# A change to a kernel

A Trainium2 kernel in raw Bass. Each change is traced through the code before it is run; then its result is given, and at the end why.

## The inputs

From the reference program:

~~~python
kernel_name = 'mk_perceiver_d2_seqx_r8_da69f1'
~~~

The reference program's inputs, by name, type and shape:

~~~text
x: float32 [2, 128, 128]
ctx_1024: float32 [2, 2048, 128]
mask_Bx1xSxS2_ff0: float32 [2, 1, 128, 2048]
L0_xattn_wq: float32 [128, 16, 8]
L0_xattn_wk: float32 [128, 16, 8]
L0_xattn_wv: float32 [128, 16, 8]
L0_xattn_wo: float32 [16, 8, 128]
L0_attn_W_dq: float32 [64, 128]
L0_attn_W_uq: float32 [128, 64]
L0_attn_W_dkv: float32 [64, 128]
L0_attn_W_uk: float32 [128, 64]
L0_attn_W_uv: float32 [128, 64]
L0_attn_W_o: float32 [128, 128]
L0_ffn_W: float32 [8, 128, 128]
L0_ffn_b: float32 [8, 128]
L0_ffn_logits: float32 [8]
L0_ffn_u: float32 [8]
L1_xattn_Wq: float32 [128, 128]
L1_xattn_Wk: float32 [128, 128]
L1_xattn_Wv: float32 [128, 128]
L1_xattn_Wo: float32 [128, 128]
L1_xattn_bo: float32 [128]
L1_attn_attn_w: float32 [384, 128]
L1_attn_attn_b: float32 [384]
L1_attn_out_w: float32 [128, 128]
L1_attn_out_b: float32 [128]
L1_ffn_router_weight: float32 [16, 128]
L1_ffn_e_bias: float32 [16]
L1_ffn_gate_w: float32 [16, 64, 128]
L1_ffn_up_w: float32 [16, 64, 128]
L1_ffn_down_w: float32 [16, 128, 64]
L1_ffn_sh_gate_w: float32 [128, 128]
L1_ffn_sh_up_w: float32 [128, 128]
L1_ffn_sh_down_w: float32 [128, 128]
~~~

## The kernel

This version passes the check below. Parts that the changes do not touch are left out, as marked.

~~~python
from contextlib import ExitStack
import numpy as np
import concourse.bass as bass
from concourse import mybir
F32 = mybir.dt.float32
BF16 = mybir.dt.bfloat16
U16 = mybir.dt.uint16
U32 = mybir.dt.uint32
I32 = mybir.dt.int32
ALU = mybir.AluOpType
ACT = mybir.ActivationFunctionType
AX = mybir.AxisListType
P = 128
B = 2
H = 16
HD = P // H
SK = 2048
# ... lines 18 to 20 left out
PARTS = 3
SLOTS = [(0, 0), (0, 1), (0, 2), (1, 0), (1, 1), (2, 0)]
K_TIMES = [sum(kp == part for kp, _ in SLOTS) for part in range(PARTS)]
K_LOADS = 2 * PARTS
HR = len(SLOTS) * HD
HOFF = 64
VW = HD + 1
VP = 32
# ... lines 29 to 31 left out
E = 16
FB = E * 64 // P
FB1 = FB + 1
GROUPS = 4
SCALE = float(HD) ** -0.5
BIG = 3.0e38
BIGHALF = 2.0e38
EPS = 1e-5
ROUTED_SCALE = 2.5
PK_A = dict(x=0, wk0=256, ident=384, wq0=512, wv0=640, wo0=768)
# ... lines 42 to 49 stand in the diff
PK_R_W = 544
# ... lines 51 to 58 stand in the diff
        sems = {}
        def S(name):
            if name not in sems:
                sems[name] = ctx.enter_context(nc.semaphore(name))
            return sems[name]
        bank = ctx.enter_context(nc.psum_tensor("bank", [P, 8, 512], F32))
        kscr = nc.dram_tensor("k_scratch", (2, B, PARTS, H, HD, SK), BF16, kind="Internal").ap()
        wA = sb("wA", [P, PK_A_W])
        wB = sb("wB", [P, PK_B_W])
        wC = sb("wC", [64, PK_C_W])
        wR = sb("wR", [1, PK_R_W])
        wM = sb("wM", [P, PK_M_W])
        ctxT_s = sb("ctxT_s", [P, B * SK])
        mask_s = sb("mask_s", [P, B, SK])
# ... lines 73 to 78 stand in the diff
        kpair = [sb(f"kpair{i}", [P, SK], BF16) for i in range(U)]
        q_rows = sb("q_rows", [P, NP, B * P], BF16)
        q_rest = sb("q_rest", [P, B * P])
        q_parts = sb("q_parts", [P, PARTS, B * P], BF16)
# ... lines 83 to 88 left out
        o_rec = sb("o_rec", [P, B, H])
# ... lines 90 to 100 left out
        xnT = sb("xnT", [P, B * P])
        dead_v = v_all[0][:, :, :, :, :].rearrange("p b k h w -> p (b k h w)")
        kexp = dead_v[:, 0:B * 4 * P].rearrange("p (b j k) -> p b j k", b=B, j=4)
# ... lines 104 to 112 stand in the diff
        w_g = sb("w_g", [P, P])
        w_gT = sb("w_gT", [P, P])
# ... lines 115 to 120 left out
        wsel = sb("wsel", [P, P])
        bsel = sb("bsel", [P, P])
# ... lines 123 to 129 stand in the diff
        r_six = sb("r_six", [P, B * GROUPS, 6])
        r_gs = sb("r_gs", [P, B, 8])
# ... lines 132 to 141 left out
        comb_parts = sb("comb_parts", [P, B, PARTS, E], BF16)
        combT = sb("combT", [PARTS * E, B * P], BF16)
# ... lines 144 to 150 stand in the diff
            return wB[:, PK_B[k]:PK_B[k] + w]
        def C_(k):
# ... lines 153 to 155 left out
        ident = A_("ident")
        ones_row = R_("ones")
        sel_o = B_("sel_o", 18)
        WK = [A_("wk0"), B_("wk1")]
        WV = [A_("wv0"), B_("wv1")]
        WQ = [A_("wq0"), B_("wq1")]
        WO = [A_("wo0"), B_("wo1")]
        def heads_ps(b):
            return bank[:, 7 - b, 256:256 + H * 9].rearrange("p (h c) -> p h c", c=9)
# ... lines 165 to 172 left out
        def _(sp):
            sp.dma_start(wA[:, 0:PK_A1_W], packA[:, 0:PK_A1_W]).then_inc(S("in_A"), 16)
            sp.dma_start(ctxT_s[:, 0:1024], ctxT[:, 0:1024]).then_inc(S("in_ctx0"), 16)
            sp.dma_start(wA[:, PK_A1_W:PK_A_W], packA[:, PK_A1_W:PK_A_W]).then_inc(S("in_A2"), 16)
            sp.dma_start(ctxT_s[:, 1024:2048], ctxT[:, 1024:2048]).then_inc(S("in_ctx1"), 16)
            sp.dma_start(selq[:, :].bitcast(U16), selq_d).then_inc(S("in_selq"), 16)
            for b in range(B):
                sp.dma_start(mask_s[:, b, :], mask[b, 0, :, :]).then_inc(S(f"in_mask{b}"), 16)
# ... lines 181 to 183 left out
            def store_k(l, b, half):
                sp.wait_ge(S("k_low"), 8 * l + 4 * b + 2 * half + 2)
# ... lines 186 to 189 left out
            def load_k(l, p, b, u):
                for a in range(2):
                    row = a * HOFF
                    for kp in range(PARTS):
# ... lines 194 to 196 left out
                        sp.dma_start(kpair[u][row:row + times * HD, :], src).then_inc(S(f"k_loaded{u}"), 16)
                        row += times * HD
            def cross_k(l, n):
                if n % NP == 0:
                    sp.wait_ge(S(f"k_stored{n // NP}"), 16 * 2 * PARTS * (l + 1))
                if l or n >= U:
                    sp.wait_ge(S("b_done"), 8 * (NN * l + n - U + 1))
                elif n == 0:
                    sp.wait_ge(S("k_ones"), U)
# ... lines 206 to 210 left out
            sp.dma_start(wB[:, :], packB).then_inc(S("in_B"), 16)
# ... lines 212 to 216 left out
            sp.dma_start(biases[:, :, :].rearrange("p k d -> p (k d)"),
                         packR[0:1, PK_R["bo1"]:PK_R["bo1"] + 3 * P].to_broadcast([P, 3 * P])).then_inc(S("in_bias"), 16)
            sp.dma_start(wC[:, :], packC).then_inc(S("in_C"), 16)
            for n in range(8, NN):
# ... lines 221 to 226 stand in the diff
            sp.dma_start(bsel[:, :], ffnb[bass.ds(idx, 1), :].to_broadcast([P, P])).then_inc(S("in_sel"), 16)
            for half in range(2):
# ... lines 229 to 236 left out
            sp.wait_ge(S("y_ready"), 2)
            sp.dma_start(out.rearrange("b t d -> t b d"), x).then_inc(S("out_done"), 16)
            sp.wait_ge(S("out_done"), 16)
# ... lines 240 to 245 stand in the diff
            def norm(ph):
                pool.wait_ge(S(f"{ph}_var"), 1)
                pool.tensor_tensor(y0[:, :], ve[:, :], mhalf[:, :], ALU.pow).then_inc(S(f"{ph}_y0"), 1)
            def prep_k(l, c):
                pool.wait_ge(S("k_mid"), 4 * l + c + 1)
                cols = slice(c * 512, (c + 1) * 512)
                pool.tensor_tensor(kparts[:, 2, cols], k_rest[c][:, :], kparts[:, 1, cols], ALU.subtract) \
                    .then_inc(S("k_low"), 1)
            def split_k(l, i):
                cols = slice((4 + i) * 512, (5 + i) * 512)
                done = 3 * (4 * l + i)
                pool.wait_ge(S("k_staged"), 4 * l + i + 1)
                pool.wait_ge(S("k_low"), 8 * l + 4 + i)
                if l and i == 0:
                    pool.wait_ge(S("k_stored1"), 16 * 2 * PARTS)
                pool.tensor_copy(kparts[:, 0, cols], s_sb[:, i, :]).then_inc(S("k_pool"), 1)
                pool.wait_ge(S("k_pool"), done + 1)
                pool.tensor_tensor(k_rest[i][:, :], s_sb[:, i, :], kparts[:, 0, cols], ALU.subtract) \
                    .then_inc(S("k_pool"), 1)
                pool.wait_ge(S("k_pool"), done + 2)
                pool.tensor_copy(kparts[:, 1, cols], k_rest[i][:, :]).then_inc(S("k_pool"), 1)
                pool.wait_ge(S("k_pool"), done + 3)
                pool.tensor_tensor(kparts[:, 2, cols], k_rest[i][:, :], kparts[:, 1, cols], ALU.subtract) \
                    .then_inc(S("k_low"), 1)
            def cross(l):
                g0 = NN * l
                for n in range(NN):
# ... lines 273 to 278 left out
                    pool.wait_ge(S("m_high"), g + 1)
                    pool.tensor_tensor(m3[:, :, HR + 1], negm[n % 2][:, :], m3[:, :, HR], ALU.subtract) \
# ... lines 281 to 304 stand in the diff
            pool.tensor_copy(ident_b[:, :], ident).then_inc(S("idents"), 1)
            for c in range(4):
# ... lines 307 to 311 left out
            pool.wait_ge(S("pv_done"), 4 * NN)
            pool.memset(v32, 0.0).then_inc(S("v32_zero"), 1)
# ... lines 314 to 325 stand in the diff
                pool.wait_ge(S("f_weight"), f // 2 + 1)
                pool.tensor_tensor(f_h[:, f, :], f_h[:, f, :], f_c[:, f, :], ALU.mult).then_inc(S("f_scaled"), 1)
        @block.scalar
        def _(act):
            act.dma_start(wR[:, :], packR).then_inc(S("in_R"), 16)
            chain = [0]
            def link(ins):
                chain[0] += 1
                ins.then_inc(S("act_link"), 1)
                act.wait_ge(S("act_link"), chain[0])
            def copy(dst, src, scale=1.0):
                return act.activation(dst, src, ACT.Copy, scale=scale)
            def prep_k(l, c):
                act.wait_ge(S("k_proj"), 4 * l + c + 1)
                if l and c == 0:
                    act.wait_ge(S("k_stored0"), 16 * 2 * PARTS)
                copy(kparts[:, 0, c * 512:(c + 1) * 512], bank[:, k_bank(l, c), :]).then_inc(S("k_high"), 1)
            def stage_k(l, i):
                act.wait_ge(S("k_ramp"), 4 * l + i + 1)
                copy(s_sb[:, i, :], bank[:, RAMP_BANK[i], :]).then_inc(S("k_staged"), 1)
            def prep_v(l, c):
                act.wait_ge(S("v_proj"), 4 * l + c + 1)
                copy(v_all[l][:, 0, c * 4:c * 4 + 4, :, 0:HD],
                     bank[:, v_bank(l, c), :].rearrange("p (k h d) -> p k h d", k=4, h=H)).then_inc(S("v_copied"), 1)
            def side_v(l, i):
                act.wait_ge(S("v_side"), 8 * l + i + 1)
                copy(v_all[l][:, 1, 2 * i:2 * i + 2, :, 0:HD],
                     bank[:, 6, 256:512].rearrange("p (k h d) -> p k h d", k=2, h=H)).then_inc(S("v_sided"), 1)
            def norm(ph):
                act.wait_ge(S(f"{ph}_xnTp"), 1)
                copy(xnT[:, :], bank[:, 0, 0:256]).then_inc(S(f"{ph}_xnT"), 1)
            def query(l):
                act.wait_ge(S("q_proj"), l + 1)
                copy(q_parts[:, 0, :], bank[:, 1, 0:256], SCALE).then_inc(S("q_high"), 1)
            def cross(l):
# ... lines 361 to 365 left out
                def put_qe(n):
                    act.wait_ge(S("qe_rows"), g0 + n + 1)
                    copy(q_exp[n % 2][:, :], bank[:, 6, 0:P]).then_inc(S("qe_put"), 1)
                def take_o(n):
                    act.wait_ge(S("pv_done"), 4 * (g0 + n + 1))
                    copy(o_sb[n % 2][:, :], bank[:, 7, 0:P]).then_inc(S("o_taken"), 1)
                def exp_unit(n, j):
# ... lines 373 to 375 left out
                    act.activation(probs[:, j % 4, :], bank[:, 4 + j % 2, :], ACT.Exp).then_inc(S("exp_done"), 1)
# ... lines 377 to 392 left out
                            prep_k(1, k1_after[n, j])
                take_o(NN - 1)
# ... lines 395 to 429 stand in the diff
            act.wait_ge(S("in_R"), 16)
            link(act.activation(gum[:, 0:8], R_("u", 8), ACT.Ln))
            act.activation(gum[:, 8:16], gum[:, 0:8], ACT.Ln, scale=-1.0).then_inc(S("gum_ln"), 1)
            act.wait_ge(S("gum_shift"), 1)
            act.activation(gum[:, 24:32], gum[:, 16:24], ACT.Exp).then_inc(S("gum_exp"), 1)
# ... lines 435 to 441 left out
            for c in range(4):
                prep_v(0, c)
            act.wait_ge(S("gum_lse"), 1)
            act.activation(gum[:, 62:63], gum[:, 33:34], ACT.Exp, scale=-1.0)
            act.wait_ge(S("in_mask1"), 16)
            act.activation(s_sb[:, 0:4, :].rearrange("p w n -> p (w n)"), mask_s[:, 1, :], ACT.Abs,
                           accum_out=flag_f[:, 1:2]).then_inc(S("mask1_sum"), 1)
# ... lines 449 to 463 left out
            act.activation(r_e[:, :, :], bank[:, 1, 0:2 * E].rearrange("p (b e) -> p b e", b=B),
                           ACT.Exp, scale=-1.0).then_inc(S("r_exp"), 1)
            def tanh(f):
                act.wait_ge(S("f_done"), f + 1)
                act.activation(f_t[:, f, :], bank[:, 3 + f % 4, 0:256], ACT.Tanh, scale=0.5) \
# ... lines 469 to 472 left out
            copy(combT[:, :], bank[0:PARTS * E, 2, 0:256]).then_inc(S("combT"), 1)
            for f in range(4, FB1):
                tanh(f)
                if f - 4 < FB // 2:
                    act.wait_ge(S("rep_done"), f - 3)
                    copy(f_c[:, 2 * f - 8:2 * f - 6, :], bank[:, r_bank(f - 4), :].rearrange("p (i t) -> p i t", i=2)) \
                        .then_inc(S("f_weight"), 1)
        @block.vector
        def _(dve):
            chain = [0]
            def link(ins):
                chain[0] += 1
                ins.then_inc(S("dve_link"), 1)
                dve.wait_ge(S("dve_link"), chain[0])
            V = nc.vector
# ... lines 488 to 494 stand in the diff
            dve.wait_ge(S("set_up"), 1)
            def fold(step):
# ... lines 497 to 506 left out
            def norm(ph, before=None, after=None):
# ... lines 508 to 513 left out
                V.tensor_scalar(ve[:, :], mv[:, :, 1], EPS, None, ALU.add).then_inc(S(f"{ph}_var"), 1)
# ... lines 515 to 520 left out
                for b in range(B):
                    V.tensor_scalar(xn[:, b, :], x[:, b, :], mv[:, b, 0:1], rstd[:, b:b + 1],
                                    ALU.subtract, ALU.mult).then_inc(S(f"{ph}_xn"), 1)
# ... lines 524 to 540 left out
            def cross(l):
# ... lines 542 to 550 left out
                def negate(n):
# ... lines 552 to 554 left out
                    V.tensor_reduce(negm[n % 2][:, :], mx[n % 2][:, :, :].rearrange("p w a -> p a w"), AX.X, ALU.max,
                                    negate=True).then_inc(S("neg_done"), 1)
                def divide():
                    dve.wait_ge(S("o_heads"), g0 + NN)
                    for b in range(B):
                        V.reciprocal(o_rec[:, b, :], heads_ps(b)[:, :, HD]).then_inc(S("o_rec"), 1)
# ... lines 561 to 569 left out
                for w in range(2):
                    maxima(1, w)
                    if w == 0:
                        negate(0)
                for n in range(NN):
# ... lines 575 to 580 left out
                    if n + 1 < NN:
                        negate(n + 1)
# ... lines 583 to 590 left out
                for b in range(B):
                    dve.wait_ge(S("o_out"), 2 * l + b + 1)
# ... lines 593 to 638 stand in the diff
                else:
                    dve.wait_ge(S("att_out"), 1)
                    link(V.tensor_tensor(x[:, :, :], bank[:, 4, 0:256].rearrange("p (b d) -> p b d", b=B), x[:, :, :],
                                         ALU.add))
            dve.wait_ge(S("in_R"), 16)
            link(V.tensor_reduce(gum[:, 34:35], R_("logits", 8), AX.X, ALU.max))
            V.tensor_scalar(gum[:, 16:24], R_("logits", 8), gum[:, 34:35], None, ALU.subtract) \
                .then_inc(S("gum_shift"), 1)
            def gum_sum():
                dve.wait_ge(S("gum_exp"), 1)
                V.tensor_reduce(gum[:, 32:33], gum[:, 24:32], AX.X, ALU.add).then_inc(S("gum_sum"), 1)
# ... lines 650 to 655 left out
            link(V.tensor_scalar(gum[:, 36:44], gum[:, 16:24], gum[:, 33:34], None, ALU.subtract))
            dve.wait_ge(S("in_mask0"), 16)
            V.tensor_scalar(s_sb[:, 4:8, :].rearrange("p w n -> p (w n)"), mask_s[:, 0, :], 0.0, None, ALU.not_equal,
                            ALU.add, accum_out=flag_f[:, 0:1])
            dve.wait_ge(S("mask1_sum"), 1)
            V.tensor_scalar(flag_f[:, 2:3], flag_f[:, 1:2], 0.0, None, ALU.not_equal).then_inc(S("flag_rows"), 1)
            dve.wait_ge(S("gum_ln"), 1)
            link(V.tensor_tensor(gum[:, 44:52], gum[:, 36:44], gum[:, 8:16], ALU.subtract))
            dve.wait_ge(S("flag_sum"), 1)
# ... lines 665 to 668 left out
            def add_bias(bias, ready):
                ready()
                link(V.tensor_tensor(x[:, :, :], x[:, :, :], bias.unsqueeze(1).to_broadcast([P, B, P]), ALU.add))
# ... lines 672 to 681 left out
            link(V.tensor_tensor(x[:, :, :], bank[:, 1, 0:256].rearrange("p (b d) -> p b d", b=B), x[:, :, :], ALU.add))
            norm("n3")
# ... lines 684 to 689 stand in the diff
            dve.wait_ge(S("r_exp"), 1)
            link(V.tensor_scalar(r_e[:, :, :], r_e[:, :, :], 1.0, None, ALU.add))
            link(V.reciprocal(r_sc[:, :, :], r_e[:, :, :]))
            link(V.tensor_tensor(r_scb[:, :, :], r_sc[:, :, :],
                                 bank[:, 1, 64:64 + E].unsqueeze(1).to_broadcast([P, B, E]), ALU.add))
            g4 = r_scb[:, :, :].rearrange("p b (g k) -> p (b g) k", k=4)
            V.tensor_tensor(r_six[:, :, 0:3], g4[:, :, 0:3], g4[:, :, 1:4], ALU.add)
            V.tensor_tensor(r_six[:, :, 3:5], g4[:, :, 0:2], g4[:, :, 2:4], ALU.add)
            link(V.tensor_tensor(r_six[:, :, 5:6], g4[:, :, 0:1], g4[:, :, 3:4], ALU.add))
            link(V.tensor_reduce(r_gs[:, :, 0:4], r_six[:, :, :].rearrange("p (b g) s -> p b g s", b=B), AX.X, ALU.max))
# ... lines 700 to 703 left out
            for b in range(B):
                last = V.match_replace(r_mr[:, b, :], r_top[:, b, :], r_gs[:, b, :], BIG)
            link(last)
            link(V.tensor_scalar(r_gm[:, :, :], r_mr[:, :, :], BIGHALF, None, ALU.is_ge))
            link(V.tensor_tensor(r_msk[:, :, :].rearrange("p b (g k) -> p b g k", k=4),
                                 r_scb[:, :, :].rearrange("p b (g k) -> p b g k", k=4),
                                 r_gm[:, :, 0:4].unsqueeze(3).to_broadcast([P, B, GROUPS, 4]), ALU.mult))
# ... lines 711 to 731 left out
            for f in range(FB1 + 1):
                if f < FB1:
# ... lines 734 to 736 left out
                    V.scalar_tensor_tensor(f_a[:, f % 2, :], f_t[:, f, :], 1.0, bank[:, 3 + f % 4, 0:256],
                                           ALU.add, ALU.mult).then_inc(S("f_silu"), 1)
# ... lines 739 to 743 left out
            for b in range(B):
                dve.wait_ge(S("down_done"), 1)
                V.tensor_tensor(x[:, b, :], bank[:, b, 0:P], x[:, b, :], ALU.add).then_inc(S("y_ready"), 1)
        @block.tensor
        def _(pe):
            T = nc.tensor
            def mm(out_, lhsT, rhs, start=True, stop=True, **kw):
                return T.matmul(out_, lhsT=lhsT, rhs=rhs, start=start, stop=stop, **kw)
            def prep_k(l, c):
                if l == 0:
                    pe.wait_ge(S(f"in_ctx{c // 2}"), 16)
                mm(bank[:, k_bank(l, c), :], WK[l], ctxT_s[:, c * 512:(c + 1) * 512]).then_inc(S("k_proj"), 1)
            def ramp_k(l, i):
# ... lines 757 to 760 left out
                mm(bank[:, RAMP_BANK[i], :], WK[l], ctxT_s[:, (4 + i) * 512:(5 + i) * 512]).then_inc(S("k_ramp"), 1)
            def v_tile(out_, l, t):
                return mm(out_, ctxT_s[:, t * P:(t + 1) * P], WV[l])
            def prep_v(l, c):
                if c >= 2:
                    pe.wait_ge(S("v_copied"), 4 * l + c - 1)
                for i in range(4):
                    last = v_tile(bank[:, v_bank(l, c), i * P:(i + 1) * P], l, 4 * c + i)
                last.then_inc(S("v_proj"), 1)
# ... lines 770 to 781 left out
            def query(l):
                mm(bank[:, 1, 0:256], WQ[l], xnT[:, :]).then_inc(S("q_proj"), 1)
# ... lines 784 to 792 left out
            def cross(l, masked):
# ... lines 794 to 806 left out
                def a_head(n, w, a):
                    rows, keys = slice(a * HOFF, (a + 1) * HOFF), slice(w * 512, (w + 1) * 512)
# ... lines 809 to 814 left out
                def b_unit(n, j):
                    k, a = j // 2, j % 2
                    rows = slice(a * HOFF, (a + 1) * HOFF)
# ... lines 818 to 886 left out
            def cross_out(l):
# ... lines 888 to 894 left out
                if l == 0:
# ... lines 896 to 898 left out
                    mm(bank[:, 4, P:2 * P], C_("w_uqT"), C_("w_dq"))
                    mm(bank[0:64, 4, 2 * P:3 * P], B_("w_uv", 64), B_("w_oT")).then_inc(S("fold1"), 1)
                pe.wait_ge(S("oT"), l + 1)
                for b in range(B):
                    last = mm(bank[:, 1 + b, 0:P], oT[:, b * P:(b + 1) * P], WO[l])
                    last.then_inc(S("o_out"), 1)
                if l == 0:
                    pe.wait_ge(S("fold1_c"), 1)
                    mm(bank[:, 5, 0:P], C_("w_dkv"), v_eff[:, :])
                    mm(bank[0:64, 5, P:2 * P], B_("w_uk", 64), w_gT[:, :]).then_inc(S("fold2"), 1)
            def self_attention(l):
                wq, wk, wv = (B_("aq"), B_("ak"), B_("av")) if l else (w_g[:, :], wk_eff[:, :], wv_eff[:, :])
                mm(bank[:, 1, 0:256], wq, xnT[:, :]).then_inc(S("q_self"), 1)
                if l == 0:
                    pe.wait_ge(S("fold3_c"), 1)
                mm(bank[:, 2, 0:256], wk, xnT[:, :]).then_inc(S("k_self"), 1)
                if l == 0:
                    pe.wait_ge(S("k_rest1"), 4 + 4)
                for b in range(B):
                    last = mm(bank[:, 3, b * P:(b + 1) * P], xnT[:, b * P:(b + 1) * P], wv)
# ... lines 919 to 964 stand in the diff
                    for b in range(B):
                        last = T.transpose(bank[:, 3, b * P:(b + 1) * P], att[:, b, :], ident)
                    last.then_inc(S("attT_p"), 1)
                    pe.wait_ge(S("attT"), 1)
                    for b in range(B):
                        last = mm(bank[:, 4, b * P:(b + 1) * P], attT[:, b * P:(b + 1) * P], B_("aoT"))
# ... lines 971 to 979 left out
            for c in range(4):
                prep_v(0, c)
            pe.wait_ge(S("q_split"), 1)
            pe.wait_ge(S("k_rest1"), 4)
# ... lines 984 to 991 stand in the diff
            pe.wait_ge(S("idents"), 1)
            entries = pe.value_load(flag_i[0:1, 0:1], min_val=0, max_val=P * B * SK)
# ... lines 994 to 998 left out
            for c in range(2):
                prep_v(1, c)
            pe.wait_ge(S("fold2_c"), 1)
# ... lines 1002 to 1010 stand in the diff
                last = mm(bank[:, 1, b * P:(b + 1) * P], xnT[:, b * P:(b + 1) * P], wsel[:, :])
            last.then_inc(S("ff_out"), 1)
# ... lines 1013 to 1022 left out
            for b in range(B):
                mm(bank[:, 1, b * E:(b + 1) * E], xnT[:, b * P:(b + 1) * P], B_("router", E))
            mm(bank[:, 1, 64:64 + E], ones_row, R_("ebias", E)).then_inc(S("r_logits"), 1)
# ... lines 1026 to 1065 left out
def constants():
    one = np.uint16(0x3F80)
    selq = np.zeros((P, 2, PARTS, P), np.uint16)
    for h in range(H):
        for s, (_, qp) in enumerate(SLOTS):
            for d in range(HD):
                selq[h * HD + d, h // 2 % 2, qp, (h % 2) * HOFF + s * HD + d] = one
    sel_o = np.zeros((P, 2, 9), np.float32)
    for t in range(4):
        for c in range(VW):
            sel_o[t * 32 + c, t // 2, c] = 1.0
    hsel = np.zeros((P, 4), np.float32)
    qsel = np.zeros((P, 4), np.float32)
    for h in range(H):
        hsel[h * HD:(h + 1) * HD, h % 4] = 1.0
        qsel[h * HD:(h + 1) * HD, h // 4] = SCALE
    rep = np.zeros((PARTS, E, FB * P), np.uint16)
# ... lines 1083 to 1094 stand in the diff
                            f["L0_xattn_wv"].reshape(P, P), f["L0_xattn_wo"].reshape(P, P)], axis=1)
    aw = f["L1_attn_attn_w"].reshape(H, 3, HD, P)
    ab = f["L1_attn_attn_b"].reshape(H, 3, HD)
    aq, ak, av = (aw[:, i].reshape(P, P).T for i in range(3))
    bq, bk, bv = (ab[:, i].reshape(P) for i in range(3))
# ... lines 1100 to 1106 stand in the diff
    down = np.concatenate([f["L1_ffn_down_w"].transpose(0, 2, 1).reshape(E * 64, P), f["L1_ffn_sh_down_w"].T], axis=0)
    packM = np.concatenate([f["L1_ffn_gate_w"].reshape(E * 64, P).T, f["L1_ffn_sh_gate_w"].T,
                            f["L1_ffn_up_w"].reshape(E * 64, P).T, f["L1_ffn_sh_up_w"].T,
# ... lines 1110 to 1116 stand in the diff
        a = np.ascontiguousarray(a)
        arrays["in_" + name] = a
        args.append(nc.dram_tensor("in_" + name, a.shape, mybir.dt.from_np(a.dtype), kind="ExternalInput").ap())
    out = nc.dram_tensor("out_0", (B, P, P), F32, kind="ExternalOutput").ap()
    perceiver_kernel(nc, *args, out)
    r = run_bass_kernel_spmd(nc, [arrays], core_ids=[0])
    return r.results[0]["out_0"]
~~~

## The check

Each version is built for the chip and then run in the instruction-level simulator with its race detector on. The run must end, and the outputs must be finite and agree with the reference within bounds. A version can fail by a data race, a semaphore race, a deadlock, NaN or inf, wrong values, a read of memory that it has not written, or a refusal by the build. The simulator fills memory that was never written with NaN and refuses most reads of bytes that still belong to an earlier tile.

## Change 1, to the kernel above

~~~diff
--- before.py
+++ after.py
@@ -42,8 +42,9 @@
 PK_A1_W = 512
 PK_A_W = 896
 PK_B = dict(wk1=0, wv1=128, wq1=256, wo1=384, w_oT=512, w_uv=640, w_uk=704, aq=768, ak=896, av=1024,
-            aoT=1152, router=1280, hsel=1296, qsel=1300, sel_o=1304, bq=1322, bk=1323)
-PK_B_W = 1324
+            aoT=1152, router=1280, hsel=1296, qsel=1300, sel_o=1304, bq=1322, bk=1323,
+            rsel=1324, fill=1328, nfill=1329, upper=1330)
+PK_B_W = 1458
 PK_C = dict(w_dq=0, w_uqT=128, w_dkv=256)
 PK_C_W = 384
 PK_R = dict(u=0, logits=8, bo1=16, bv=144, bout=272, ebias=400, ones=416)
@@ -51,8 +52,12 @@
 PK_M = dict(gate=0, up=1152, down=2304)
 PK_M_W = 3456
 K1_BANK = (0, 1, 2, 3)
-SUB_POOL = (0, 1, 3, 5)
-def perceiver_kernel(nc, packA, packB, packC, packR, packM, ffnW, ffnb, mask, ctxT, selq_d, rep_d, out):
+A_BANK = (4, 5, 6, 7)
+T_BANK = ((0, 1, 2, 3), (4, 1, 2, 3))
+NEG_BANK = (4, 5)
+PV_BANK = (0, 6)
+BACK_BANK = (7, 5)
+def perceiver_kernel(nc, packA, packB, packC, packR, packM, ffnW, ffnb, mask, ctxT, selq_d, rep_d, cm_d, out):
     with ExitStack() as ctx:
         def sb(name, shape, dt=F32):
             return ctx.enter_context(nc.sbuf_tensor(name, shape, dt))
@@ -73,6 +78,7 @@
         selq = sb("selq", [P, 2 * PARTS * P], BF16)
         rep = sb("rep", [PARTS * E, FB * P], BF16)
         ident_b = sb("ident_b", [P, P], BF16)
+        cm = sb("cm", [P, 2, P], BF16)
         kparts = sb("kparts", [P, PARTS, B * SK], BF16)
         k_rest = [sb(f"k_rest{i}", [P, 512]) for i in range(4)]
         v_all = [sb(f"v_all{l}", [P, B, KB, H, VW]) for l in range(2)]
@@ -104,9 +110,16 @@
         qexp = dead_v[:, B * 4 * P + B * H * VP:2 * B * 4 * P + B * H * VP].rearrange("p (b g q) -> p b g q", b=B, g=4)
         v32 = dead_v[:, B * 4 * P:B * 4 * P + B * H * VP].rearrange("p (b h w) -> p b h w", b=B, h=H)
         s_sb = sb("s_sb", [P, 2 * 4, 512])
-        pT = mask_s[:, :, :].rearrange("p b (w n) -> p (b w) n", n=512)
+        wide = mask_s[:, :, :].rearrange("p b (w n) -> p (b w) n", n=512)
         o_flat = sb("o_flat", [P, B, 512])
-        s_mx = sb("s_mx", [P, 8, 4])
+        q_s = sb("q_s", [P, B, P])
+        k_s = sb("k_s", [P, B, P])
+        bq_s = sb("bq_s", [P, 1])
+        s_neg = sb("s_neg", [P, B, P])
+        s_row = sb("s_row", [P, B, 4, P])
+        suf = sb("suf", [P, B, H, VW])
+        e_fill = sb("e_fill", [P, B, H])
+        o_fill = sb("o_fill", [P, B, H, VW])
         s_rec = sb("s_rec", [P, B, H])
         att = sb("att", [P, B, P])
         attT = sb("attT", [P, B * P])
@@ -123,7 +136,8 @@
         biases = sb("biases", [P, 3, P])
         flag_f = sb("flag_f", [P, 3])
         flag_i = sb("flag_i", [1, 1], I32)
-        ones_col = sb("ones_col", [P, 1])
+        ones_sq = sb("ones_sq", [P, P])
+        ones_col = ones_sq[:, 0:1]
         r_e = sb("r_e", [P, B, E])
         r_sc = sb("r_sc", [P, B, E])
         r_scb = sb("r_scb", [P, B, E])
@@ -144,7 +158,7 @@
         f_t = s_sb[:, :, :].rearrange("p w n -> p (w n)")[:, 0:FB1 * 256].rearrange("p (f t) -> p f t", t=256)
         f_h = dead_v[:, 0:FB1 * 256].rearrange("p (f t) -> p f t", t=256)
         f_a = kpair[0][:, :].bitcast(F32)[:, 0:512].rearrange("p (i t) -> p i t", i=2)
-        f_c = pT[:, 0:4, :].rearrange("p w (i t) -> p (w i) t", t=256)
+        f_c = wide[:, 0:4, :].rearrange("p w (i t) -> p (w i) t", t=256)
         def A_(k, w=P):
             return wA[:, PK_A[k]:PK_A[k] + w]
         def B_(k, w=P):
@@ -221,6 +235,7 @@
                 cross_k(0, n)
             sp.dma_start(wM[:, :], packM).then_inc(S("in_M"), 16)
             sp.dma_start(rep[:, :].bitcast(U16), rep_d).then_inc(S("in_M"), 16)
+            sp.dma_start(cm[:, :, :].rearrange("p t k -> p (t k)").bitcast(U16), cm_d).then_inc(S("in_cm"), 16)
             sp.wait_ge(S("idx"), 1)
             idx = sp.value_load(gidx[0:1, 0:1], min_val=0, max_val=7)
             sp.dma_start(wsel[:, :], ffnW[bass.ds(idx, 1), :, :]).then_inc(S("in_sel"), 16)
@@ -240,6 +255,7 @@
         @block.gpsimd
         def _(pool):
             pool.memset(mhalf[:, :], -0.5).then_inc(S("mhalf"), 1)
+            pool.memset(s_neg[:, :, :], 0.0).then_inc(S("neg_zero"), 1)
             two_ones = float(np.array([0x3F80, 0x3F80], np.uint16).view(np.float32)[0])
             for i in range(U):
                 pool.memset(kpair[i][:, :].bitcast(F32), two_ones).then_inc(S("k_ones"), 1)
@@ -281,24 +297,12 @@
                         .then_inc(S("m_rows"), 1)
                     if n < 4:
                         split_k(l, n)
-            def causal(l):
-                for w in range(8):
-                    pool.wait_ge(S("s_copied"), 8 * l + w + 1)
-                    v = s_sb[:, w, :].rearrange("p (h k) -> p h k", h=4)
-                    pool.affine_select(out=v, in_=v, compare_op=ALU.is_ge, fill=(-BIG if l == 0 else -10000.0),
-                                       base=0, pattern=[[0, 4], [-1, P]], channel_multiplier=1) \
-                        .then_inc(S("s_masked"), 1)
-                    if l and w == 2:
-                        pool.wait_ge(S("v32"), 2)
-                        pool.wait_ge(S("in_bias"), 16)
-                        v = v32[:, :, :, 0:HD]
-                        bias = biases[:, 1, :].rearrange("p (h d) -> p h d", h=H).unsqueeze(1)
-                        pool.tensor_tensor(v, v, bias.to_broadcast([P, B, H, HD]), ALU.add).then_inc(S("v_biased"), 1)
-                    if w - 1 in SUB_POOL:
-                        pool.wait_ge(S("s_max"), 8 * l + w)
-                        v = s_sb[:, w - 1, :].rearrange("p (h k) -> p h k", h=4)
-                        pool.tensor_tensor(v, v, s_mx[:, w - 1, :].unsqueeze(2).to_broadcast([P, 4, P]),
-                                           ALU.subtract).then_inc(S("s_sub_pool"), 1)
+            def bias_v():
+                pool.wait_ge(S("v32"), 2)
+                pool.wait_ge(S("in_bias"), 16)
+                v = v32[:, :, :, 0:HD]
+                bias = biases[:, 1, :].rearrange("p (h d) -> p h d", h=H).unsqueeze(1)
+                pool.tensor_tensor(v, v, bias.to_broadcast([P, B, H, HD]), ALU.add).then_inc(S("v_biased"), 1)
             pool.wait_ge(S("mhalf"), 1)
             norm("n0")
             pool.wait_ge(S("in_A"), 16)
@@ -314,12 +318,11 @@
             pool.wait_ge(S("v32_zero"), 1)
             pool.memset(v32[:, :, :, HD:HD + 1], 1.0).then_inc(S("v32_ones"), 1)
             norm("n1")
-            causal(0)
             norm("n2")
             norm("n3")
             cross(1)
             norm("n4")
-            causal(1)
+            bias_v()
             norm("n5")
             for f in range(FB):
                 pool.wait_ge(S("f_inner"), f + 1)
@@ -395,35 +398,45 @@
                 act.wait_ge(S("oT_p"), l + 1)
                 copy(oT[:, :], bank[:, 0, 0:256]).then_inc(S("oT"), 1)
             def self_attention(l):
-                def s_copy(w):
-                    act.wait_ge(S("s_done"), 8 * l + w + 1)
-                    copy(s_sb[:, w, :], bank[:, 4 + w % 4, :]).then_inc(S("s_copied"), 1)
-                def s_exp(w):
-                    done = sum(k in SUB_POOL for k in range(w + 1))
-                    if w in SUB_POOL:
-                        act.wait_ge(S("s_sub_pool"), len(SUB_POOL) * l + done)
-                    else:
-                        act.wait_ge(S("s_sub"), (8 - len(SUB_POOL)) * l + w + 1 - done)
-                    act.activation(s_sb[:, w, :], s_sb[:, w, :], ACT.Exp).then_inc(S("s_exp"), 1)
-                def p_copy(w):
-                    act.wait_ge(S("p_trans"), 8 * l + w + 1)
-                    copy(pT[:, w, :], bank[:, w % 2, :]).then_inc(S("p_copied1"), 1)
-                for w in range(8 + 8):
-                    if w < 8:
-                        s_copy(w)
-                    if w == 1:
-                        act.wait_ge(S("v_self"), l + 1)
-                        act.wait_ge(S("v32_ones"), 1)
-                        copy(v32[:, :, :, 0:HD], bank[:, 3, 0:256].rearrange("p (b h d) -> p b h d", b=B, d=HD)) \
-                            .then_inc(S("v32"), 1)
-                    if 3 <= w < 11:
-                        s_exp(w - 3)
-                    if 5 <= w < 13 and (w - 5) % 2:
-                        p_copy(w - 5)
-                    if w in (10, 13):
-                        b = (w - 5) // 8
-                        act.wait_ge(S("pv_self"), 8 * l + 4 * b + 4)
-                        copy(o_flat[:, b, :], bank[:, 2 + b, :]).then_inc(S("o_flat"), 1)
+                wide_q = bank[:, 1, 0:256].rearrange("p (b q) -> p b q", b=B)
+                wide_k = bank[:, 2, 0:256].rearrange("p (b k) -> p b k", b=B)
+                act.wait_ge(S("k_self"), l + 1)
+                if l:
+                    act.activation(k_s[:, :, :], wide_k, ACT.Identity, bias=B_("bk", 1)).then_inc(S("k_s"), 1)
+                    act.wait_ge(S("bq_s"), 1)
+                    act.activation(q_s[:, :, :], wide_q, ACT.Identity, bias=bq_s[:, :], scale=SCALE).then_inc(S("q_s"), 1)
+                else:
+                    copy(k_s[:, :, :], wide_k).then_inc(S("k_s"), 1)
+                    copy(q_s[:, :, :], wide_q, SCALE).then_inc(S("q_s"), 1)
+                act.wait_ge(S("v_self"), l + 1)
+                act.wait_ge(S("v32_ones"), 1)
+                copy(v32[:, :, :, 0:HD], bank[:, 3, 0:256].rearrange("p (b h d) -> p b h d", b=B, d=HD)) \
+                    .then_inc(S("v32"), 1)
+                if l:
+                    act.wait_ge(S("suf_done"), 1)
+                    copy(suf[:, :, :, :], bank[:, 0, 0:B * H * VW].rearrange("p (b h c) -> p b h c", b=B, c=VW)) \
+                        .then_inc(S("suf"), 1)
+                def exp_fill(b):
+                    act.wait_ge(S("s_neg"), 2 * l + b + 1)
+                    act.activation(e_fill[:, b, :].rearrange("p (g j) -> p g j", g=4),
+                                   s_neg[:, b, :].rearrange("p (g r) -> p g r", g=4)[:, :, 0:4], ACT.Exp,
+                                   bias=B_("fill", 1)).then_inc(S("e_fill"), 1)
+                def exp_group(b, g):
+                    act.wait_ge(S("st_done"), 8 * l + 4 * b + g + 1)
+                    act.activation(s_sb[:, 4 * b + g, :], bank[:, T_BANK[b][g], :], ACT.Exp).then_inc(S("s_exp"), 1)
+                def flat(b):
+                    act.wait_ge(S("pv_self"), 8 * l + 4 * b + 4)
+                    copy(o_flat[:, b, :], bank[:, PV_BANK[b], :]).then_inc(S("o_flat"), 1)
+                if l:
+                    exp_fill(0)
+                for g in range(4):
+                    exp_group(0, g)
+                flat(0)
+                if l:
+                    exp_fill(1)
+                for g in range(4):
+                    exp_group(1, g)
+                flat(1)
                 if l:
                     act.wait_ge(S("attT_p"), 1)
                     copy(attT[:, :], bank[:, 3, 0:256]).then_inc(S("attT"), 1)
@@ -488,7 +501,7 @@
             for i in range(2):
                 V.memset(m_rows[i][:, :], 0.0).then_inc(S("m_zero"), 1)
                 V.memset(v_all[i][:, :, :, :, HD:VW], 1.0).then_inc(S("v_zero"), 1)
-            V.memset(ones_col[:, :], 1.0)
+            V.memset(ones_sq[:, :], 1.0)
             V.memset(r_gs[:, :, :], -BIG)
             V.memset(r_top[:, :, :], BIG)
             V.memset(r_top4[:, :, :], BIG).then_inc(S("set_up"), 1)
@@ -593,46 +606,63 @@
                     last = V.tensor_tensor(x[:, b, :], bank[:, 1 + b, 0:P], x[:, b, :], ALU.add)
                 link(last)
             def self_attention(l, within=None):
-                bk, bq = (B_("bk", 1), B_("bq", 1)) if l else (0.0, 0.0)
-                for b in range(B):
-                    dve.wait_ge(S("q_self"), l + 1)
-                    q = bank[:, 1, b * P:(b + 1) * P].unsqueeze(1).to_broadcast([P, 4, P])
-                    V.scalar_tensor_tensor(qexp[:, b, :, :], q, bq,
-                                           B_("qsel", 4).unsqueeze(2).to_broadcast([P, 4, P]), ALU.add, ALU.mult) \
-                        .then_inc(S("qexp"), 1)
-                    dve.wait_ge(S("k_self"), l + 1)
-                    k = bank[:, 2, b * P:(b + 1) * P].unsqueeze(1).to_broadcast([P, 4, P])
-                    V.scalar_tensor_tensor(kexp[:, b, :, :], k, bk,
-                                           B_("hsel", 4).unsqueeze(2).to_broadcast([P, 4, P]), ALU.add, ALU.mult) \
-                        .then_inc(S("kexp"), 1)
-                def s_max(w):
-                    dve.wait_ge(S("s_masked"), 8 * l + w + 1)
-                    V.tensor_reduce(s_mx[:, w, :], s_sb[:, w, :].rearrange("p (h k) -> p h k", h=4), AX.X, ALU.max) \
-                        .then_inc(S("s_max"), 1)
-                def s_sub(w):
-                    dve.wait_ge(S("s_max"), 8 * l + w + 1)
-                    v = s_sb[:, w, :].rearrange("p (h k) -> p h k", h=4)
-                    V.tensor_tensor(v, v, s_mx[:, w, :].unsqueeze(2).to_broadcast([P, 4, P]), ALU.subtract) \
-                        .then_inc(S("s_sub"), 1)
-                def p_copy(w):
-                    dve.wait_ge(S("p_trans"), 8 * l + w + 1)
-                    V.tensor_copy(pT[:, w, :], bank[:, w % 2, :]).then_inc(S("p_copied0"), 1)
-                for w in range(8 + 4):
-                    if w < 8:
-                        s_max(w)
-                        if w not in SUB_POOL:
-                            s_sub(w)
-                    if w >= 4 and (w - 4) % 2 == 0:
-                        p_copy(w - 4)
-                if within:
-                    within()
-                for b in range(B):
+                heads4 = B_("hsel", 4).unsqueeze(2).to_broadcast([P, 4, P])
+                def expand_k(b):
+                    dve.wait_ge(S("k_s"), l + 1)
+                    V.tensor_tensor(kexp[:, b, :, :], k_s[:, b, :].unsqueeze(1).to_broadcast([P, 4, P]), heads4,
+                                    ALU.mult).then_inc(S("kexp"), 1)
+                def expand_q(b):
+                    dve.wait_ge(S("q_s"), l + 1)
+                    V.tensor_tensor(qexp[:, b, :, :], q_s[:, b, :].unsqueeze(1).to_broadcast([P, 4, P]), heads4,
+                                    ALU.mult).then_inc(S("qexp"), 1)
+                def s_max(b):
+                    dve.wait_ge(S("sa_done"), 2 * l + b + 1)
+                    neg = s_neg[:, b, :].rearrange("p (g r) -> p g r", g=4)[:, :, 0:4]
+                    if l == 0 and b == 0:
+                        dve.wait_ge(S("neg_zero"), 1)
+                    for i in range(2):
+                        last = V.tensor_reduce(neg[:, 2 * i:2 * i + 2, :],
+                                               bank[:, 4 + 2 * i:6 + 2 * i, :].rearrange("p g (j k) -> p g j k", j=4),
+                                               AX.X, ALU.max, negate=True)
+                    if l:
+                        link(last)
+                        last = V.tensor_scalar(neg, neg, B_("nfill", 1), None, ALU.min)
+                    last.then_inc(S("s_neg"), 1)
+                def rows(b):
+                    dve.wait_ge(S("neg_t"), 2 * l + b + 1)
+                    if l:
+                        dve.wait_ge(S("st_done"), 4 * b + 4)
+                    V.tensor_tensor(s_row[:, b, :, :],
+                                    bank[:, NEG_BANK[b], 0:P].unsqueeze(1).to_broadcast([P, 4, P]),
+                                    B_("rsel", 4).unsqueeze(2).to_broadcast([P, 4, P]), ALU.mult) \
+                        .then_inc(S("s_row"), 1)
+                def finish(b):
+                    if l:
+                        dve.wait_ge(S("suf"), 1)
+                        dve.wait_ge(S("e_fill"), b + 1)
+                        link(V.tensor_tensor(o_fill[:, b, :, :], suf[:, b, :, :],
+                                             e_fill[:, b, :].unsqueeze(2).to_broadcast([P, H, VW]), ALU.mult))
                     dve.wait_ge(S("o_back"), 2 * l + b + 1)
-                    o = bank[:, 5 + b, :].rearrange("p (h w) -> p h w", w=VP)
+                    o = bank[:, BACK_BANK[b], :].rearrange("p (h w) -> p h w", w=VP)
+                    if l:
+                        link(V.tensor_tensor(o_fill[:, b, :, :], o_fill[:, b, :, :], o[:, :, 0:VW], ALU.add))
+                        o = o_fill[:, b, :, :]
                     link(V.reciprocal(s_rec[:, b, :], o[:, :, HD]))
                     V.tensor_tensor(att[:, b, :].rearrange("p (h d) -> p h d", h=H), o[:, :, 0:HD],
                                     s_rec[:, b, :].unsqueeze(2).to_broadcast([P, H, HD]), ALU.mult) \
                         .then_inc(S("att"), 1)
+                expand_k(0)
+                expand_q(0)
+                expand_k(1)
+                s_max(0)
+                expand_q(1)
+                rows(0)
+                s_max(1)
+                rows(1)
+                if within:
+                    within()
+                for b in range(B):
+                    finish(b)
                 dve.wait_ge(S("att"), 2 * l + 2)
                 if l == 0:
                     link(V.tensor_tensor(x[:, :, :], att[:, :, :], x[:, :, :], ALU.add))
@@ -684,6 +714,7 @@
             query(1)
             add_bias(biases[:, 0, :], lambda: dve.wait_ge(S("in_bias"), 16))
             cross(1)
+            V.tensor_scalar(bq_s[:, :], B_("bq", 1), SCALE, None, ALU.mult).then_inc(S("bq_s"), 1)
             norm("n4")
             self_attention(1, lambda: add_bias(biases[:, 2, :], lambda: None))
             norm("n5")
@@ -919,46 +950,85 @@
                 last.then_inc(S("v_self"), 1)
                 if l == 0:
                     pe.wait_ge(S("v_copied"), 6)
-                def scores(w):
-                    b, g = w // 4, w % 4
+                    pe.wait_ge(S("in_cm"), 16)
+                def group(g):
+                    return slice(32 * g, 32 * g + 32)
+                def mask(o, t):
+                    mm(o, ident_b[:, :], cm[:, t, :].unsqueeze(1).to_broadcast([P, 4, P]), stop=False)
+                def scores(b):
+                    for g in range(4):
+                        if b and g == 0:
+                            pe.wait_ge(S("s_row"), 2 * l + 1)
+                        mask(bank[:, A_BANK[g], :].rearrange("p (j k) -> p j k", j=4), 0)
+                    pe.wait_ge(S("q_s"), l + 1)
+                    pe.wait_ge(S("kexp"), 2 * l + b + 1)
+                    for g in range(4):
+                        last = mm(bank[:, A_BANK[g], :], q_s[group(g), b, :],
+                                  kexp[group(g), b, :, :].rearrange("p j k -> p (j k)"), start=False)
+                    last.then_inc(S("sa_done"), 1)
+                def turned(b):
+                    if b == 0:
+                        pe.wait_ge(S("kexp"), 2 * l + 2)
+                        pe.wait_ge(S("v32"), l + 1)
+                        if l:
+                            pe.wait_ge(S("suf"), 1)
+                    else:
+                        pe.wait_ge(S("s_neg"), 2 * l + 2)
+                        pe.wait_ge(S("s_exp"), 8 * l + 4)
+                    pe.wait_ge(S("k_s"), l + 1)
+                    for g in range(4):
+                        mask(bank[:, T_BANK[b][g], :].rearrange("p (j k) -> p j k", j=4), 1)
                     pe.wait_ge(S("qexp"), 2 * l + b + 1)
-                    pe.wait_ge(S("kexp"), 2 * l + b + 1)
-                    if w >= 4:
-                        pe.wait_ge(S("s_copied"), 8 * l + w - 3)
-                    mm(bank[:, 4 + w % 4, :], qexp[:, b, g, :],
-                       kexp[:, b, :, :].rearrange("p j k -> p (j k)")).then_inc(S("s_done"), 1)
-                def transposes(w):
-                    pe.wait_ge(S("s_exp"), 8 * l + w + 1)
-                    if w >= 2:
-                        pe.wait_ge(S(f"p_copied{w % 2}"), 4 * l + w // 2)
-                    for h in range(4):
-                        last = T.transpose(bank[:, w % 2, h * P:(h + 1) * P], s_sb[:, w, h * P:(h + 1) * P], ident)
-                    last.then_inc(S("p_trans"), 1)
-                def values(w):
-                    b, g = w // 4, w % 4
-                    pe.wait_ge(S(f"p_copied{w % 2}"), 4 * l + w // 2 + 1)
+                    for g in range(4):
+                        mm(bank[:, T_BANK[b][g], :], k_s[group(g), b, :],
+                           qexp[group(g), b, :, :].rearrange("p j q -> p (j q)"), start=False, stop=False)
+                def neg_rows(b):
+                    pe.wait_ge(S("s_neg"), 2 * l + b + 1)
+                    T.transpose(bank[:, NEG_BANK[b], 0:P], s_neg[:, b, :], ident).then_inc(S("neg_t"), 1)
+                def subtract(b):
+                    pe.wait_ge(S("s_row"), 2 * l + b + 1)
+                    for g in range(4):
+                        mm(bank[:, T_BANK[b][g], :], ones_sq[group(g), :],
+                           s_row[group(g), b, :, :].rearrange("p j q -> p (j q)"), start=False) \
+                            .then_inc(S("st_done"), 1)
+                def values(b, g):
+                    if g == 0 and b == 0:
+                        pe.wait_ge(S("v_biased"), 1) if l else pe.wait_ge(S("v32"), 1)
+                    pe.wait_ge(S("s_exp"), 8 * l + 4 * b + g + 1)
                     for t in range(4):
-                        last = mm(bank[t * 32:(t + 1) * 32, 2 + b, g * P:(g + 1) * P], v32[:, b, 4 * g + t, :],
-                                  pT[:, w, t * P:(t + 1) * P])
+                        last = mm(bank[t * 32:(t + 1) * 32, PV_BANK[b], g * P:(g + 1) * P], v32[:, b, 4 * g + t, :],
+                                  s_sb[:, 4 * b + g, t * P:(t + 1) * P])
                     last.then_inc(S("pv_self"), 1)
                 def back(b):
                     pe.wait_ge(S("o_flat"), 2 * l + b + 1)
+                    if b == 0:
+                        pe.wait_ge(S("s_neg"), 2 * l + 2)
+                    else:
+                        pe.wait_ge(S("s_row"), 2 * l + 2)
                     for g in range(4):
-                        last = T.transpose(bank[:, 5 + b, g * P:(g + 1) * P], o_flat[:, b, g * P:(g + 1) * P], ident)
+                        last = T.transpose(bank[:, BACK_BANK[b], g * P:(g + 1) * P], o_flat[:, b, g * P:(g + 1) * P], ident)
                     last.then_inc(S("o_back"), 1)
-                for w in range(8 + 6):
-                    if w == 0:
-                        for u in range(1):
-                            scores(u)
-                    if w + 1 < 8:
-                        scores(w + 1)
-                    if 4 <= w < 12:
-                        transposes(w - 4)
-                    if w >= 6:
-                        if w == 6:
-                            pe.wait_ge(S("v_biased"), 1) if l else pe.wait_ge(S("v32"), 1)
-                        values(w - 6)
+                scores(0)
+                if l:
+                    pe.wait_ge(S("v_biased"), 1)
+                    for b in range(B):
+                        last = mm(bank[:, 0, b * H * VW:(b + 1) * H * VW].rearrange("p (h c) -> p h c", c=VW),
+                                  B_("upper"), v32[:, b, :, 0:VW])
+                    last.then_inc(S("suf_done"), 1)
+                turned(0)
+                neg_rows(0)
+                scores(1)
+                subtract(0)
+                values(0, 0)
+                values(0, 1)
+                values(0, 2)
+                neg_rows(1)
+                turned(1)
+                values(0, 3)
+                subtract(1)
                 back(0)
+                for g in range(4):
+                    values(1, g)
                 back(1)
                 if l:
                     pe.wait_ge(S("att"), 4)
@@ -984,8 +1054,8 @@
             pe.wait_ge(S("in_selq"), 16)
             place_q()
             pe.wait_ge(S("flag_rows"), 1)
-            mm(bank[0:1, 7, 0:1], flag_f[:, 0:1], ones_col[:, :], stop=False)
-            mm(bank[0:1, 7, 0:1], flag_f[:, 2:3], ones_col[:, :], start=False).then_inc(S("flag_sum"), 1)
+            mm(bank[0:1, 7, 0:1], flag_f[:, 0:1], ones_col, stop=False)
+            mm(bank[0:1, 7, 0:1], flag_f[:, 2:3], ones_col, start=False).then_inc(S("flag_sum"), 1)
             pe.wait_ge(S("flag"), 1)
             pe.wait_ge(S("m_zero"), 2)
             pe.wait_ge(S("v_copied"), 4)
@@ -1002,9 +1072,9 @@
             mm(bank[:, 4, 0:P], C_("w_dkv"), k_effT[:, :]).then_inc(S("fold3"), 1)
             norm("n1")
             self_attention(0)
-            prep_v(1, 2)
             pe.wait_ge(S("att"), 2)
-            prep_v(1, 3)
+            for c in range(2, 4):
+                prep_v(1, c)
             norm("n2")
             pe.wait_ge(S("in_sel"), 32)
             for b in range(B):
@@ -1083,12 +1153,21 @@
     for e in range(E):
         rep[:, e, e * 64:(e + 1) * 64] = one
     rep = rep.reshape(PARTS * E, FB * P)
-    return selq.reshape(P, 2 * PARTS * P), sel_o.reshape(P, 18), hsel, qsel, rep
+    rsel = np.zeros((P, 4), np.float32)
+    for g in range(4):
+        for j in range(4):
+            rsel[32 * g + j, j] = 1.0
+    fill = np.full((P, 1), -10000.0, np.float32)
+    fill[P - 1] = -BIG
+    later = np.arange(P)[:, None] < np.arange(P)[None, :]
+    low = np.uint16(np.float32(-BIG).view(np.uint32) >> 16)
+    cm = np.stack([np.where(later, low, np.uint16(0)), np.where(later.T, low, np.uint16(0))], axis=1).astype(np.uint16)
+    return cm.reshape(P, 2 * P), rsel, fill, later.T.astype(np.float32), selq.reshape(P, 2 * PARTS * P), sel_o.reshape(P, 18), hsel, qsel, rep
 def kernel(**inp):
     import concourse.bacc as bacc
     from concourse.bass_utils import run_bass_kernel_spmd
     f = {k: np.ascontiguousarray(v) for k, v in inp.items()}
-    selq, sel_o, hsel, qsel, rep = constants()
+    cm, rsel, fill, upper, selq, sel_o, hsel, qsel, rep = constants()
     x = f["x"]
     ident = np.eye(P, dtype=np.float32)
     packA = np.concatenate([x[0], x[1], f["L0_xattn_wk"].reshape(P, P), ident, f["L0_xattn_wq"].reshape(P, P),
@@ -1100,7 +1179,7 @@
     packB = np.concatenate([f["L1_xattn_Wk"].T, f["L1_xattn_Wv"].T, f["L1_xattn_Wq"].T, f["L1_xattn_Wo"].T,
                             f["L0_attn_W_o"].T, f["L0_attn_W_uv"], f["L0_attn_W_uk"], aq, ak, av,
                             f["L1_attn_out_w"].T, f["L1_ffn_router_weight"].T, hsel, qsel, sel_o,
-                            bq[:, None], bk[:, None]], axis=1)
+                            bq[:, None], bk[:, None], rsel, fill, -fill, upper], axis=1)
     packC = np.concatenate([f["L0_attn_W_dq"], f["L0_attn_W_uq"].T, f["L0_attn_W_dkv"]], axis=1)
     packR = np.concatenate([f["L0_ffn_u"], f["L0_ffn_logits"], f["L1_xattn_bo"], bv, f["L1_attn_out_b"],
                             f["L1_ffn_e_bias"], np.ones(P, np.float32)])[None, :]
@@ -1110,7 +1189,7 @@
                             down.reshape(FB1, P, P).transpose(1, 0, 2).reshape(P, FB1 * P)], axis=1)
     ctxT = f["ctx_1024"].reshape(B * SK, P).T
     ins = dict(packA=packA, packB=packB, packC=packC, packR=packR, packM=packM, ffnW=f["L0_ffn_W"], ffnb=f["L0_ffn_b"],
-               mask=f["mask_Bx1xSxS2_ff0"], ctxT=ctxT, selq_d=selq, rep_d=rep)
+               mask=f["mask_Bx1xSxS2_ff0"], ctxT=ctxT, selq_d=selq, rep_d=rep, cm_d=cm)
     nc = bacc.Bacc("TRN2", target_bir_lowering=False, num_devices=1)
     arrays, args = {}, []
     for name, a in ins.items():
~~~

### Trace

1. Hunks in order.
 - Constants: PK_B gains rsel, fill, nfill, upper (width 1458); bank tables A, T, NEG, PV, BACK replace SUB_POOL; argument cm_d.
 - Buffers: cm, q_s, k_s, bq_s, s_neg, s_row, suf, e_fill, o_fill added; s_mx removed; pT renamed wide; ones_col becomes a column of ones_sq.
 - SP: DMA of cm, semaphore in_cm.
 - Pool: zeroes s_neg (neg_zero); causal replaced by bias_v.
 - ACT: q_s, k_s, v32, suf, e_fill, eight group exps, o_flat.
 - DVE: ones_sq memset; expand, s_max, rows, finish; bq_s.
 - PE: masks, scores, turned, neg_rows, subtract, values, back; prep_v(1,2) moves behind att.
 - Host: the new constants, packB and ins.

2. Packing. 1324+4=1328 (fill), 1329 (nfill), 1330+128=1458. The host order `rsel, fill, -fill, upper` matches. `cm_d` is last in `ins` and last before `out`; constants() returns cm, rsel, fill, upper, selq... and is unpacked in that order. No remaining printed use of SUB_POOL, pT or s_mx.

3. Mathematics of scores. hsel marks partition h*8..h*8+7 in column h%4, so rows 32g..32g+31 hold heads 4g..4g+3. `mm(bank[A_BANK[g]], q_s[group(g)], kexp[group(g)])` therefore gives [q, (j,k)] for head 4g+j. The mask product ident.T @ cm[:,0] puts about -3e38 where q<k; cm[:,1]=later.T puts it where row k exceeds column q. Both orientations are right. low is a truncated bf16, finite; adding a score and a negated maximum stays finite, and Exp gives 0. Is the scale kept? q*SCALE + bq*SCALE equals the old (q+bq)*SCALE; bk is added to k unscaled. Yes.

4. The -10000 fill of layer 1. The old kernel let masked keys contribute exp(-10000-max). Now neg=min(-max, 10000), e_fill=exp(neg+fill), and suf uses upper[k,q]=1 for k>q over v32 with its ones column. finish adds suf*e_fill to numerator and denominator. Row 127 has fill -BIG, nfill BIG, so neg is untouched and e_fill is 0. Consistent.

5. Row tiles. K=32 operands start at 0, 32, 64, 96, which the Trainium skill (TensorE page) lists as legal. That skill's PSUM page forbids different row tiles in one bank at once: of the K=32 products of `self_attention`, each A or T bank gets only tile g's, and the mask there is full-array, which uses every row group. Among the products of a score group start=True is only on the mask, so accumulation stays in one group per bank. suf: two start=True matmuls in bank 0 on disjoint columns 0..143 and 144..287; nothing accumulates. Output widths are 512 or less.

6. Banks by hand, l=0. q, k, v projections land in 1, 2, 3. PE then masks 4..7 with only `v_copied` 6 and `in_cm`. Could fold results in 4 and 5 still be read? fold3_c is waited before k_self and fold2_c before fold3. heads_ps in 6 and 7 was read by DVE divide before x, hence before norm n1 and xnT. Closed.
 scores(0): q_s>=1, kexp>=1, sa_done=1. s_max(0) reads 4..7 in two instructions, s_neg=1.
 turned(0): kexp>=2, v32>=1, k_s>=1, and q_s already waited, so ACT has left banks 1, 2, 3; bank 0's xnT copy preceded the projections.
 neg_rows(0) waits s_neg>=1 and writes bank 4, already reduced. rows(0) reads bank 4, s_row=1. scores(1) waits s_row>=1 before bank 4, and 5..7 were released by s_neg.

7. Later half. subtract(0) gives st_done 1..4; exp_group(0,g) reads banks 0..3. values(0,0) waits s_exp>=1, exactly the read of bank 0 it overwrites. neg_rows(1) writes bank 5 after s_neg>=2. turned(1) waits s_neg>=2 (bank 4) and s_exp>=4 (banks 1..3). values(0,3) completes pv_self=4; flat(0) reads bank 0. back(0) writes bank 7 after s_neg 2; values(1,g) writes bank 6, same release; back(1) writes bank 5 after s_row>=2, meaning rows(1) has read NEG. All closed.

8. Does any cycle exist? DVE order: expand_k0, q0, k1, s_max0, q1, rows0, s_max1, rows1, finish. rows0 needs neg_t 1, which needs turned(0): qexp 1, kexp 2, both issued earlier. s_max1 needs scores(1), which needs rows0. rows1 needs neg_rows(1), which follows values(0,2); that needs s_exp 3 from ACT, whose st_done comes from subtract(0) after rows0. ACT flat(0) precedes exp_group(1,·); it needs values(0,3), which needs nothing of b=1 beyond qexp 2 and s_neg 2. back(0) waits flat(0); finish needs o_back. No cycle.

9. Layer 1. Base counts: st_done 8, s_exp 8, pv_self 8, s_neg 2. exp_group(0,0) waits 9. PE waits v_biased, then suf_done; ACT waits suf_done after incrementing v32=2, and Pool's bias_v needs only v32 2 and in_bias. turned(0) waits suf before masking bank 0. exp_fill(0) waits s_neg 3, exp_fill(1) waits 4, reached by s_max(1) without ACT's later work. rows(b) waits st_done 4 or 8, covering layer 0's reads of s_row. s_neg is rewritten in place only after `link(last)`; the earlier reduce is in front of it in a FIFO engine. bq_s is written before norm n4, and ACT waits its semaphore.

10. First writers. s_neg off-columns: Pool memset, taken by DVE at l=0, b=0 through neg_zero, and passed to PE by s_neg. cm: in_cm 16. wB: DVE and ACT read it only after layer 0's k projection, whose weight is derived from it. ones_sq is fully memset before set_up. o_fill and suf are fully written before use. kexp/v32/qexp occupy separate ranges 0..1023, 1024..2047, 2048..3071 of dead_v.

11. Reuse of s_sb: PE now reads it in values. The next writer, ACT stage_k(1,i), waits k_ramp from PE, later on the in-order PE matmul stream; f_t comes after attention 1. q_s, k_s rewrites at l=1 wait k_self 2, downstream of att. attT uses bank 3, aoT bank 4, after att 4.

12. prep_v(1,2) and (1,3) now both follow att>=2, which covers the reads of banks 7 and 5 and, through back, the exps and o_flat. ACT's matching copies are on left-out lines; nothing printed after att depends on them circularly.

13. Space: growth is about 11 KiB per partition (s_row 4096, three of 1024, two of 1152, the rest small). U, NP and several buffers are left out, so no total can be formed; this is the residual doubt, with operand acceptance.

14. Weighing: no fault was found. The riskiest access is values(0,0) overwriting T bank 0, closed by `pe.wait_ge(S("s_exp"), 8 * l + 4 * b + g + 1)`; next is turned(1) over bank 4, closed by `s_neg` 2l+2. The forecast is a pass.

Verdict before the run: it passes the check (chance of passing: 80 in 100).

### Result

The version passed the check. It also gave the right result on a Trainium2 chip.

## Why change 1 passed

A near version failed with a data race:

~~~text
PsumBankConflict: PSUM bank conflict (core 0): Activation READ(bank) and the earlier DVE READ(bank) both use PSUM bank 2, partitions 0-31, and nothing orders them: the earlier instruction is DVE instruction #154 and engine Activation is only synchronized with DVE instructions through #151.
[cut]
~~~

From that version to this one:

~~~diff
--- before.py
+++ after.py
@@ -401,14 +401,12 @@
                 wide_q = bank[:, 1, 0:256].rearrange("p (b q) -> p b q", b=B)
                 wide_k = bank[:, 2, 0:256].rearrange("p (b k) -> p b k", b=B)
-                act.wait_ge(S("q_self"), l + 1)
+                act.wait_ge(S("k_self"), l + 1)
                 if l:
+                    act.activation(k_s[:, :, :], wide_k, ACT.Identity, bias=B_("bk", 1)).then_inc(S("k_s"), 1)
                     act.wait_ge(S("bq_s"), 1)
                     act.activation(q_s[:, :, :], wide_q, ACT.Identity, bias=bq_s[:, :], scale=SCALE).then_inc(S("q_s"), 1)
-                    act.wait_ge(S("k_self"), l + 1)
-                    act.activation(k_s[:, :, :], wide_k, ACT.Identity, bias=B_("bk", 1)).then_inc(S("k_s"), 1)
                 else:
+                    copy(k_s[:, :, :], wide_k).then_inc(S("k_s"), 1)
                     copy(q_s[:, :, :], wide_q, SCALE).then_inc(S("q_s"), 1)
-                    act.wait_ge(S("k_self"), l + 1)
-                    copy(k_s[:, :, :], wide_k).then_inc(S("k_s"), 1)
                 act.wait_ge(S("v_self"), l + 1)
                 act.wait_ge(S("v32_ones"), 1)
@@ -609,10 +607,9 @@
                 link(last)
             def self_attention(l, within=None):
-                bk = B_("bk", 1) if l else 0.0
                 heads4 = B_("hsel", 4).unsqueeze(2).to_broadcast([P, 4, P])
                 def expand_k(b):
-                    dve.wait_ge(S("k_self"), l + 1)
-                    k = bank[:, 2, b * P:(b + 1) * P].unsqueeze(1).to_broadcast([P, 4, P])
-                    V.scalar_tensor_tensor(kexp[:, b, :, :], k, bk, heads4, ALU.add, ALU.mult).then_inc(S("kexp"), 1)
+                    dve.wait_ge(S("k_s"), l + 1)
+                    V.tensor_tensor(kexp[:, b, :, :], k_s[:, b, :].unsqueeze(1).to_broadcast([P, 4, P]), heads4,
+                                    ALU.mult).then_inc(S("kexp"), 1)
                 def expand_q(b):
                     dve.wait_ge(S("q_s"), l + 1)
~~~

The easiest break is bank 2 just after the key projection. PE's `k_self` orders a reader behind the matmul, but it does not order two readers against each other. In the passing version only ACT reads bank 2 there, for `k_s`. DVE's `expand_k` waits `dve.wait_ge(S("k_s"), l + 1)` and reads the SBUF copy, so its first access follows ACT's read.

In the near version `expand_k` waited only `k_self` and read `bank[:, 2, b * P:(b + 1) * P]` itself, while ACT waited `k_self` and read `wide_k` from the same bank. The message gives exactly that: Activation READ and DVE READ, bank 2, partitions 0-31, with DVE known to Activation only through #151 while the read is #154. The source lines are not printed in it, but `expand_k` is the likely #154, as the differing lines hold the only DVE read of bank 2 in the printed `self_attention` code.

The deciding rule is the Trainium skill's PSUM page: two engines on one bank and quadrant collide even when both only read. There it is measured as `PSUM_COLLISION` with wrong data, so a chip would be at risk; no chip run of the near version is shown. ACT's reads still stand in the passing version and are safe because DVE's `self_attention` no longer touches bank 2.

The trace in hindsight. The trace reached the pass, but never asked whether ACT and DVE both read bank 2; step 6 came nearest with "ACT has left banks 1, 2, 3", and step 8 closed the wait cycle.

Step 9 is false in "PE waits v_biased, then suf_done": PE waits `v_biased` and increments `suf_done` with `.then_inc(S("suf_done"), 1)`; only ACT waits on it.

Other numbers recount: `exp_group(0, 0)` at layer 1 waits 9, the dead_v ranges are 0..1023, 1024..2047 and 2048..3071, and growth is 11032 bytes net of `s_mx`.

Step 12 rests partly on left-out ACT lines and step 13 could not form a total. The pass settles the space and operand doubts.

To carry over. When a change adds a second engine's read of a PSUM bank, check that a semaphore orders the two readers with each other, since both waiting on the producing matmul does not; a copy to SBUF that the second engine waits for, as with `k_s`, removes the conflict.
